# A change to a kernel

A Trainium2 kernel in Tile. Each change is traced through the code before it is run; then its result is given, and at the end why.

## The inputs

From the reference program:

~~~python
kernel_name = 'mk_conv_attn_hybrid_d2_conv_nchw128_096a44'
~~~

The reference program's inputs, by name, type and shape:

~~~text
x: float32 [32, 128, 56, 56]
L0_conv_dw_kernel: float32 [128, 1, 7, 7]
L0_conv_dw_bias: float32 [128]
L0_conv_ln_gamma: float32 [128]
L0_conv_ln_beta: float32 [128]
L0_conv_Wg: float32 [128, 8]
L0_conv_bg: float32 [8]
L0_conv_W1: float32 [8, 128, 512]
L0_conv_b1: float32 [8, 512]
L0_conv_W2: float32 [8, 512, 128]
L0_conv_b2: float32 [8, 128]
L0_conv_layer_scale: float32 [128, 1, 1]
L1_attn_w_qkv: float32 [128, 384]
L1_attn_b_qkv: float32 [384]
L1_attn_w_proj: float32 [128, 128]
L1_attn_b_proj: float32 [128]
L1_ffn_gate_w: float32 [64, 128]
L1_ffn_gate_b: float32 [64]
L1_ffn_weight1: float32 [64, 129, 512]
L1_ffn_weight2: float32 [64, 513, 128]
~~~

## The kernel

This version passes the check below. Parts that the changes do not touch are left out, as marked.

~~~python
from contextlib import ExitStack
import concourse.bass as bass
import concourse.tile as tile
from concourse import mybir
from concourse.masks import make_identity
from concourse._compat import with_exitstack
F32 = mybir.dt.float32
I32 = mybir.dt.int32
U32 = mybir.dt.uint32
AF = mybir.ActivationFunctionType
ALU = mybir.AluOpType
AX = mybir.AxisListType
PSUM = bass.MemoryType.PSUM
DRAM = bass.MemoryType.DRAM
P = 128
# ... lines 16 to 20 left out
def conv_attn_hybrid_kernel(
# ... lines 22 to 41 left out
    weight1: bass.AP,
    weight2: bass.AP,
    out: bass.AP,
):
    nc = tc.nc
    N, C, H, W = x.shape
    HW = H * W
    T = N * HW
# ... lines 50 to 54 left out
    GR = 16
# ... lines 56 to 61 left out
    E2 = gate_w.shape[0]
    FF2 = weight1.shape[2]
    NF2 = FF2 // P
    NK = N // 2
    NG = T // GT
    GPP = 2 * HW // GT
    TC = T // P
    assert C == P and N % 2 == 0 and (2 * HW) % GT == 0 and CAP % GR == 0 and E == 8
    assert T < 2**24 and ROWS < 2**24
    dram = ctx.enter_context(tc.tile_pool(name="dram", bufs=1, space=DRAM))
    conv_d = dram.tile([N, C, HW], F32, name="conv_d")
    t_d = dram.tile([T, C], F32, name="t_d")
    xb_d = dram.tile([ROWS, RW], F32, name="xb_d")
    t2_d = dram.tile([N, C, HW], F32, name="t2_d")
    mk_d = dram.tile([N, E2, HW], F32, name="mk_d")
    al_d = dram.tile([T], F32, name="al_d")
    fo_d = dram.tile([N, E2, C], F32, name="fo_d")
    band_d = dram.tile([C, KS * 2 * H], F32, name="band_d")
    const = ctx.enter_context(tc.tile_pool(name="const", bufs=1))
    ident = const.tile([P, P], F32, name="ident")
    make_identity(nc, ident)
    ones = const.tile([P, P], F32, name="ones")
    nc.vector.memset(ones, 1.0)
    turn = const.tile([C, C], F32, name="turn")
    root = float(C) ** -0.5
    nc.vector.tensor_scalar(turn, ident, (1.0 / C) / (1.0 - root), None, ALU.subtract)
    nc.vector.memset(turn[:, C - 1 : C], root)
    nc.gpsimd.affine_select(
        out=turn, in_=turn, pattern=[[0, C]], compare_op=ALU.not_equal, fill=root,
        base=1 - C, channel_multiplier=1,
    )
    most = const.tile([C, 1], F32, name="most")
    nc.vector.memset(most, 1.0)
    nc.gpsimd.affine_select(
        out=most, in_=most, pattern=[[0, 1]], compare_op=ALU.not_equal, fill=0.0,
# ... lines 97 to 103 left out
    def over(t, n):
        return t.unsqueeze(2).to_broadcast([t.shape[0], t.shape[1], n])
    def across(t, n):
        return t.unsqueeze(1).to_broadcast([t.shape[0], n, t.shape[1]])
    def segments(gl):
        got, t0 = [], gl * GT
        while t0 < (gl + 1) * GT:
            im = t0 // HW
            n = min((gl + 1) * GT, (im + 1) * HW) - t0
            got.append((im, t0 - im * HW, t0 - gl * GT, n))
# ... lines 114 to 149 left out
    def in_turn(works):
        works, going = iter(works), []
        while True:
            new = next(works, None)
            if new is not None:
                going.append(new)
# ... lines 156 to 159 left out
    HP = P // 2
    NB = N // 2
    WH, CH = W // 2, C // 2
# ... lines 163 to 165 left out
    assert H <= HP and N % 2 == 0 and W % 2 == 0 and NB * (WH + 1) * 4 <= 2048
    assert H % 2 == 0 and HH <= QP
    with tc.tile_pool(name="cv_c", bufs=1) as cc, tc.tile_pool(
        name="cv", bufs=3
    ) as cv, tc.tile_pool(name="cv_p", bufs=8, space=PSUM) as cvp:
        wt = cc.tile([C, KS, KS], F32, name="wt")
        nc.sync.dma_start(wt.rearrange("c a b -> c (a b)"), dw_kernel.rearrange("c o a b -> c (o a b)"))
        gp = cc.tile([C, KS, 2 * H], F32, name="gp")
# ... lines 174 to 177 left out
        bias = cc.tile([P, C], F32, name="bias")
        nc.sync.dma_start(bias, dw_bias.partition_broadcast(P))
        nbuf = 3
        bands = [cc.tile([P, KS, 2 * H], F32, name=f"band{i}") for i in range(nbuf)]
        turned_bands = [cc.tile([P, KS + NO, 2, QP], F32, name=f"br{i}") for i in range(nbuf)]
        xins = [cc.tile([P, N, WP], F32, name=f"xin{i}") for i in range(nbuf)]
# ... lines 184 to 188 left out
        def products(c, part):
# ... lines 190 to 193 left out
            for a in range(taps):
                for r in range(2):
                    rows = slice(r * HP, r * HP + H)
                    for b in range(2):
                        imgs = slice(b * NB, (b + 1) * NB)
                        if part < 2:
                            at_ = 2 * a + part
                            w_, m_ = at_, xi[rows, imgs, at_ : at_ + 2 * wide - 1 : 2]
                        else:
                            w_, m_ = (0, KS, KS + 1, KS + 2)[a], xs[rows, imgs, a : a + WH]
                        for i in range(2):
                            q = i * HP + b * QP
                            nc.tensor.matmul(
                                pss[r][q : q + QP], bt[rows, w_, i, :], m_,
                                start=(a == 0), stop=(a == taps - 1),
                                tile_position=(r * HP, q), skip_group_check=True,
# ... lines 210 to 212 left out
        for c in range(CH):
            bt, br, xi = bands[c % nbuf], turned_bands[c % nbuf], xins[c % nbuf]
            for r in range(2):
                rows, cr = slice(r * HP, r * HP + H), r * CH + c
                nc.sync.dma_start(
                    bt[rows].rearrange("p a b -> p (a b)")[:, :BL],
# ... lines 219 to 222 left out
                nc.sync.dma_start(
                    xi[rows, :, PAD : PAD + W], x[:, cr].rearrange("n h w -> h n w")
# ... lines 225 to 232 left out
            xs = sums_of_x[c] = cv.tile([P, N, WP // 2], F32, name="xs")
# ... lines 234 to 237 left out
            ot = cv.tile([P, NB, 2, W], F32, name="ot", bufs=3)
            for r in range(2):
                cr = r * CH + c
                ea = cv.tile([P, NB, WH], F32, name="ea", bufs=4)
                nc.scalar.copy(ea, evens[r])
                mine = slice(r * HP, (r + 1) * HP)
                for i in range(2):
                    of = slice(i * HP, (i + 1) * HP)
                    nc.vector.scalar_tensor_tensor(
                        ot[mine, :, i, 0::2], odds[r][of, :, :WH], bias[of, cr : cr + 1], ea[of],
# ... lines 248 to 252 left out
                for i in range(2):
                    of = slice(i * HP, (i + 1) * HP)
                    nc.vector.tensor_tensor(
                        ot[mine, :, i, 1::2], ea[of], odds[r][of, :, 1:], ALU.subtract
                    )
                for b in range(2):
                    q = r * HP + b * QP
                    nc.scalar.dma_start(
                        cview[cr][:, b * NB : (b + 1) * NB, :],
                        ot[q : q + HH].rearrange("p n i w -> p n (i w)"),
# ... lines 263 to 266 left out
    ch = chosen.enter_context(tc.tile_pool(name="ch", bufs=1))
# ... lines 268 to 272 left out
    NQ = 4
    NGR = CAP // GR + E
    NBIG = NGR // P
    NREST = NQ * (NGR - NBIG * P)
# ... lines 277 to 302 left out
    own = ch.tile([P, E], F32, name="own")
    nc.vector.tensor_scalar(own, count[:, :E], lanef[:, 0:1], None, ALU.is_equal)
# ... lines 305 to 316 left out
    before = tb.tile([P, P], F32, name="before")
# ... lines 318 to 336 left out
    HALF = 2.0**23
    key = pa_.tile([P, E, TC], F32, name="key")
    less = pa_.tile([P, 1], F32, name="less")
    nc.vector.memset(less, -HALF)
# ... lines 341 to 343 left out
    with tc.tile_pool(name="rt_c", bufs=1) as cc, tc.tile_pool(
        name="rt", bufs=6
    ) as rt, tc.tile_pool(name="rt_p", bufs=8, space=PSUM) as rtp:
# ... lines 347 to 349 left out
        gam = cc.tile([C, 1], F32, name="gam")
        nc.sync.dma_start(gam, ln_gamma.unsqueeze(1))
        nc.sync.dma_start(bet, ln_beta.unsqueeze(1))
        wg = cc.tile([C, E], F32, name="wg")
        nc.sync.dma_start(wg, Wg)
        bgt = cc.tile([P, E], F32, name="bgt")
        nc.sync.dma_start(bgt, bg.partition_broadcast(P))
        jm = cc.tile([C, C], F32, name="jm")
        nc.vector.tensor_scalar(jm, ident, 1.0 / C, None, ALU.subtract)
        raw = cc.tile([C, RO], F32, name="raw")
        nc.vector.tensor_copy(raw[:, :C], ident)
        nc.vector.tensor_copy(raw[:, C : C + C], turn)
        nc.vector.tensor_copy(raw[:, C + C :], wg)
        ps = rtp.tile([P, RO], F32, name="pa", tag="pc")
        nc.tensor.matmul(ps, bet.to_broadcast([C, P]), raw, start=True, stop=True)
# ... lines 365 to 367 left out
        ps = rtp.tile([P, RO], F32, name="pa", tag="pc")
        nc.tensor.matmul(ps, jm, raw, start=True, stop=True)
        nc.vector.tensor_copy(rw, ps)
        CE = C + E
        jl = cc.tile([C, CE], F32, name="jl")
# ... lines 373 to 377 left out
        pe, ve, ac, gp = (InOrder(e) for e in (nc.tensor, nc.vector, nc.scalar, nc.gpsimd))
        ss = cc.tile([P, TC], F32, name="ss")
# ... lines 380 to 405 left out
        def raws(c):
            ps, ts = banks.pop(c), tiles_of(c)
            ve.tensor_copy(lgs[:, ts.start : ts.stop, :], ps[:, : len(ts), C:])
            if c in sqs:
                ve.tensor_reduce(
                    ss[:, ts.start : ts.stop], sqs.pop(c), AX.X, ALU.add
                )
        def cols(u):
            return slice(u * UT, (u + 1) * UT)
# ... lines 415 to 423 left out
        def scaled(u):
# ... lines 425 to 429 left out
            gp.tensor_tensor(lg, lg, over(r, E), ALU.mult)
            gp.tensor_tensor(lg, lg, across(cb[:, C:], UT), ALU.add)
        def same(out, a, b):
            ve.tensor_tensor(out, a, over(b, E), ALU.is_equal)
# ... lines 434 to 463 left out
        def shares(u):
# ... lines 465 to 468 left out
            ve.tensor_scalar(p, p, 2.0 * HALF, None, ALU.mult)
        def keyed(u):
            w = unit(u, "rest")
            gp.tensor_tensor(w, w, over(unit(u, "i0"), E), ALU.mult)
# ... lines 473 to 485 left out
        for u in range(NU):
            for i, what in enumerate(stages):
                due.setdefault(-(-(u + 1) * UT // TB) + lag + apart * i, []).append((what, u))
        loaded, c = 0, 0
        while c < NC_ or due:
            while loaded < NG and loaded <= c * TB // GJ + ahead:
                load(loaded)
                loaded += 1
            for what, u in sorted(due.pop(c, ()), key=lambda w: w[1]):
# ... lines 495 to 502 left out
    with tc.tile_pool(name="sel", bufs=1) as se, tc.tile_pool(
        name="sel2", bufs=2
    ) as s2, tc.tile_pool(name="sel_p", bufs=2, space=PSUM) as sep:
# ... lines 506 to 509 left out
        pe, ve, ac, gp = (InOrder(e) for e in (nc.tensor, nc.vector, nc.scalar, nc.gpsimd))
# ... lines 511 to 545 left out
        def taken(b, h):
            up = s2.tile([P, 2, EH], F32, name=f"up{h}")
            ve.tensor_scalar(up, tots.pop(h), float(T - CAP), 2.0 ** (24 - b), ALU.is_le, ALU.mult)
            cut[h] = halves[:, h] if b == 24 else s2.tile([P, 2, EH], F32, name=f"cut{h}")
            gp.tensor_tensor(cut[h], up, under.pop(h), ALU.add)
# ... lines 551 to 568 left out
        for e in range(E):
# ... lines 570 to 584 left out
            eqs.append(eq)
# ... lines 586 to 620 left out
        ps = counted["ps"] = tbp.tile([P, JB, E], F32, name="gram", tag="tb")
# ... lines 622 to 626 left out
    def sets_placed(pe, ve):
        ps = counted.pop("ps")
        sized = tb.tile([P, JB, E], F32, name="sized")
        ve.tensor_tensor(sized, ps, over(place, E), ALU.mult)
# ... lines 631 to 633 left out
        ve.tensor_tensor(spread, over(own, E), across(part, E), ALU.mult)
        ps = tbp.tile([P, E, E], F32, name="sizes", tag="tb")
        pe.matmul(ps, ones, spread, start=True, stop=True)
# ... lines 637 to 658 left out
    def granules(pe, ve):
# ... lines 660 to 687 left out
        nthb = nth.unsqueeze(1).to_broadcast([P, E, NBLK])
        ve.tensor_tensor(
            far, nthb.unsqueeze(3).to_broadcast(b4),
            firsts[:, :, :E].unsqueeze(2).to_broadcast(b4), ALU.is_ge,
        )
        ve.tensor_tensor(far, far, steps.unsqueeze(2).to_broadcast(b4), ALU.mult)
# ... lines 694 to 707 left out
        def by_fill(t):
            return t.rearrange("p (i r) b -> p i (r b)", i=S // FW).unsqueeze(2).to_broadcast(f4)
# ... lines 710 to 712 left out
        ve.tensor_tensor(
            till, by_fill(size),
            count[:, :FQ].unsqueeze(1).unsqueeze(3).to_broadcast(f4), ALU.add,
# ... lines 716 to 719 left out
        ps = tbp.tile([P, S // FW], F32, name="ends", tag="tb")
        for i in range(S // FW):
            pe.matmul(
                ps[: FQ * FW, i : i + 1], till[:, i].rearrange("p a b -> p (a b)"), ident[:, 0:1],
# ... lines 724 to 726 left out
    with tc.tile_pool(name="sc_c", bufs=1) as cc, tc.tile_pool(
        name="sc", bufs=4
    ) as sc, tc.tile_pool(name="sc_p", bufs=2, space=PSUM) as scp:
        so_far = sc.tile([P, GJ + 1, S], F32, name="so_far")
        nc.vector.memset(so_far[:, GJ, :], 0.0)
        XS = 6
        outs_ = [cc.tile([P, GJ, 2, RW], F32, name=f"xs{i}") for i in range(XS)]
        adds = [cc.tile([P, GJ, 2, C], F32, name=f"add{i}") for i in range(3)]
        for ad in adds:
            nc.scalar.copy(ad[:, :, 0, :], across(cb[:, :C], GJ))
        def to_rows(d, idx, row):
# ... lines 738 to 745 left out
            if d:
                tc.declare_no_dep(s.ins, group="rows", reason="no two tokens have one row")
            tc.add_to_no_dep_group("rows", s.ins)
# ... lines 749 to 751 left out
        pe, ve, ac = (InOrder(e) for e in (nc.tensor, nc.vector, nc.scalar))
        def load(g):
            pr, gl = divmod(g, GPP)
            ct = cts[g] = sc.tile([C, GT], F32, name="ct", bufs=5)
            xg = xgs[g] = sc.tile([C, GT], F32, name="xg", bufs=5)
# ... lines 757 to 762 left out
        def sets(g):
            nonlocal so_far
            bits = sc.tile(e3, F32, name="bits", bufs=2)
# ... lines 766 to 768 left out
            mask = sc.tile([P, GJ], F32, name="mask", bufs=2)
            ve.tensor_reduce(mask, bits, AX.X, ALU.add)
            of = ofs[g] = sc.tile([P, GJ, S], F32, name="of")
            ve.tensor_tensor(
                of, over(mask, S), across(code.rearrange("p a b -> p (a b)"), GJ), ALU.is_equal
            )
            was, so_far = so_far, sc.tile([P, GJ + 1, S], F32, name="so_far")
# ... lines 776 to 781 left out
        def ranks(g):
            ps = nexts[g] = scp.tile([P, GJ, S], F32, name="ps")
            pe.matmul(ps, before, ofs[g], start=True, stop=False)
            pe.matmul(ps, ones, counts.pop(g)[:, :GJ, :], start=False, stop=g >= FIRST)
        def ranks_based(g):
            pe.matmul(nexts[g], ones, based, start=False, stop=True)
        def places(g):
            of = ofs.pop(g)
            ve.tensor_tensor(of, of, nexts.pop(g), ALU.mult)
            at_ = sc.tile([P, GJ], F32, name="at", bufs=2)
            ve.tensor_reduce(at_, of, AX.X, ALU.add)
            rds[g] = sc.tile([P, GJ], I32, name="rd", bufs=8)
# ... lines 794 to 796 left out
        def turn_x(g):
            xg, ad = xgs.pop(g), adds[g % 3]
            for j0, j1 in CHUNKS:
                ps = scp.tile([P, 4, C], F32, name="px", bufs=2)
                for j in range(j0, j1):
                    pe.matmul(ps[:, j - j0, :], by_tile(xg)[:, j, :], turn, start=True, stop=True)
                ac.copy(ad[:, j0:j1, 1, :], ps[:, : j1 - j0, :])
        def weights(g):
            gates = gated[g] = sc.tile(e3, F32, name="gates", bufs=3)
# ... lines 806 to 810 left out
        def tails(g):
            cols = slice(g * GJ, (g + 1) * GJ)
            xs, gates = outs_[g % XS], gated.pop(g)
            ve.tensor_tensor(gates, gates, over(share[:, cols], E), ALU.mult)
# ... lines 815 to 818 left out
        def rows(g, j0=0, j1=GJ):
# ... lines 820 to 835 left out
        def send(g):
            rd, xs = rds.pop(g), outs_[g % XS]
# ... lines 838 to 851 left out
        rows(0, 0, GJ - 1)
        done.add((rows, 0))
# ... lines 854 to 862 left out
        rows(0, GJ - 1, GJ)
        once(send, 0)
        for g in range(1, 4):
            all_of(
                (load, g + 2), (add_beta, g), (turn_x, g), (weights, g), (sets, g), (ranks, g),
                (tails, g), (rows, g), (places, g), (send, g),
            )
        for k in range(4, NG + 4):
            for back, what in (
                (-1, load), (0, sets), (3, tails), (1, ranks), (1, add_beta), (2, weights),
                (4, send), (3, rows), (2, places), (2, turn_x),
            ):
                once(what, k - back)
# ... lines 876 to 881 left out
    with tc.tile_pool(name="ex_w", bufs=2) as ew, tc.tile_pool(
        name="ex", bufs=3
    ) as exp, tc.tile_pool(name="ex_p", bufs=2, space=PSUM) as exps:
# ... lines 885 to 887 left out
        nc.vector.tensor_scalar(lsq, turn, lst, None, ALU.mult)
        def turned(src, dst):
            n = src.shape[1]
            ps = exps.tile([P, NF, P], F32, name="p_w", bufs=1)
            for f in range(n):
                pe.transpose(ps[:, f, :], src[:, f, :], ident)
            sT = ew.tile([C, NF, P], F32, name="wT")
            nc.scalar.copy(sT[:, :n, :], ps[:, :n, :])
# ... lines 896 to 899 left out
            nc.scalar.copy(dst, ps[:, :n, :])
            yield
        def gather(e, b):
            rows, n = (P, GR) if b < NBIG else (min(P, NREST - (b - NBIG) * P), GR // NQ)
            xs = exp.tile([P, GR, RW], F32, name="xe", bufs=5)
            gp.indirect_dma_start(
                out=xs[:rows, :n].rearrange("p r c -> p (r c)"),
                out_offset=None,
                in_=xb_d.rearrange("(g r) c -> g (r c)", r=n),
                in_offset=bass.IndirectOffsetOnAxis(ap=pi[:rows, e, b : b + 1], axis=0),
            )
            return xs, rows, n
# ... lines 912 to 924 left out
        def expert(e):
# ... lines 926 to 933 left out
            nc.sync.dma_start(b2r[:, 0, :], b2[e].partition_broadcast(P))
# ... lines 935 to 939 left out
            weights[e] = w1, b1t, w2, b2t[:, 0, :]
            yield from turned(w2r, w2)
            yield from turned(b2r, b2t)
        steps = []
        for i, (e, b) in enumerate(blocks):
            n = GR if b < NBIG else GR // NQ
            steps += [(i, e, s0) for s0 in range(0, n, SB)]
        def rows_in(k):
            i, e, s0 = steps[k]
            xa, rows, n = got[i]
            pt = exps.tile([C, SB, P], F32, name="ept")
            for j in range(SB):
                pe.transpose(pt[:, j, :rows], xa[:rows, s0 + j, :C], ident[:rows, :rows])
            xT = xTs[k] = exp.tile([C, SB, P], F32, name="xeT")
            nc.vector.tensor_copy(xT[:, :, :rows], pt[:, :, :rows])
        def hidden(k):
            i, e, s0 = steps[k]
            rows, xT, (w1, b1t) = got[i][1], xTs.pop(k), weights[e][:2]
            hT = hTs[k] = exp.tile([P, NF, SB, P], F32, name="hT")
            for f in range(NF):
                ph = exps.tile([P, SB, P], F32, name="ph", bufs=3)
                pe.matmul(
                    ph[:, :, :rows], w1[:, f * P : (f + 1) * P], xT[:, :, :rows],
                    start=True, stop=True,
                )
                nc.scalar.activation(
                    hT[:, f, :, :rows], ph[:, :, :rows], AF.Gelu, bias=b1t[:, f : f + 1]
                )
        def rows_out(k):
            i, e, s0 = steps[k]
            (xa, rows, n), hT, (w2, b2t) = got[i], hTs.pop(k), weights[e][2:]
            xs = xa[:, s0 : s0 + SB]
            py = exps.tile([P, SB, C], F32, name="py")
            for j in range(SB):
                for f in range(NF):
                    pe.matmul(
                        py[:rows, j, :], hT[:, f, j, :rows], w2[:, f, :],
                        start=(f == 0), stop=(f == NF - 1),
                    )
            ys = exp.tile([P, SB, C], F32, name="ys", bufs=10)
            nc.vector.tensor_tensor(ys[:rows], py[:rows], across(b2t, SB)[:rows], ALU.add)
            nc.vector.tensor_tensor(
                ys[:rows], ys[:rows],
                xs[:rows, :, C + 1 + e : C + 2 + e].to_broadcast([rows, SB, C]), ALU.mult,
            )
            for j in range(SB):
                s = gp.indirect_dma_start(
                    out=t_d,
                    out_offset=bass.IndirectOffsetOnAxis(ap=xs[:rows, j, C : C + 1].bitcast(I32), axis=0),
                    in_=ys[:rows, j, :],
                    in_offset=None,
                    bounds_check=T - 1,
                    oob_is_err=False,
                    compute_op=ALU.add,
                )
                if i % NBLK or s0 or j:
                    tc.declare_no_dep(s.ins, group=f"add{e}", reason="no token comes twice")
                tc.add_to_no_dep_group(f"add{e}", s.ins)
        expert(0)
        turning = expert_turned(0)
        for i in range(AHEAD):
            fetched(i)
        for k in range(-2, len(steps)):
            if k >= 0 and steps[k][2] == 0:
                fetched(steps[k][0] + AHEAD)
                if steps[k][0] % NBLK == 0 and steps[k][1] + 1 < E:
                    expert(steps[k][1] + 1)
            if k + 2 < len(steps):
                rows_in(k + 2)
            if 0 <= k + 1 < len(steps):
                hidden(k + 1)
            if k >= 0:
                if k == 0:
                    run(turning)
                rows_out(k)
            if k >= 0 and k + 6 < len(steps) and steps[k + 6][1] != steps[k + 5][1]:
                turning = expert_turned(steps[k + 6][1])
            next(turning, None)
# ... lines 1018 to 1023 stand in the diff
    NS = E2 // Q
    assert N * Q == P and 2 * NS <= 2 * E2
# ... lines 1026 to 1035 stand in the diff
        name="at", bufs=2
    ) as at, tc.tile_pool(name="at_p", bufs=2, space=PSUM) as atp:
        tc.keep_in_program_order(
            nc.scalar.preload_act_table_set("natural_log_exp_and_others")
        )
        def bank(name):
            return atp.tile([P, 4, P], F32, name=name, tag="tp", bufs=3)
        wr = at.tile([C, 3 * C], F32, name="wr", tag="lg", bufs=1)
        nc.sync.dma_start(wr, w_qkv)
        ps = bank("p_w")[:, :3, :].rearrange("p a c -> p (a c)")
        nc.tensor.matmul(ps, turn, wr, start=True, stop=True)
        wq = cc.tile([C, 3 * C], F32, name="wq")
        nc.vector.tensor_copy(wq, ps)
        nc.sync.dma_start(wq[C - 1 : C, :], b_qkv.partition_broadcast(1))
        nc.vector.tensor_scalar(wq[:, :C], wq[:, :C], float(C) ** -0.5, None, ALU.mult)
        wpr = big.tile([C, C], F32, name="wpr", tag="s", bufs=5)
        nc.sync.dma_start(wpr, w_proj)
        ps = bank("p_w")
        nc.tensor.transpose(ps[:, 0, :], wpr, ident)
        wpT = big.tile([C, C], F32, name="wpT", tag="ev", bufs=3)
        nc.vector.tensor_copy(wpT, ps[:, 0, :])
        ps = bank("p_w")
        nc.tensor.matmul(ps[:, 0, :], wpT, turn, start=True, stop=True)
        wp = cc.tile([C, C], F32, name="wp")
        nc.vector.tensor_scalar(wp, ps[:, 0, :], -1.0, None, ALU.mult)
        bpr = cc.tile([C, 1], F32, name="bpr")
        nc.sync.dma_start(bpr, b_proj.unsqueeze(1))
        gw = at.tile([E2, C], F32, name="gw", tag="pb", bufs=1)
        nc.sync.dma_start(gw, gate_w)
        gb = cc.tile([2 * E2, 1], F32, name="gb")
        for im in range(2):
            nc.sync.dma_start(gb[im * E2 : (im + 1) * E2, :], gate_b.unsqueeze(1))
        ps = bank("p_w")
        nc.tensor.transpose(ps[:, 0, :E2], gw, ident[:E2, :E2])
        gwr = cc.tile([C, E2], F32, name="gwr")
        nc.vector.tensor_copy(gwr, ps[:, 0, :E2])
        ps = bank("p_w")
        nc.tensor.matmul(ps[:, 0, :E2], turn, gwr, start=True, stop=True)
        gwT = cc.tile([C, E2 + 1], F32, name="gwT")
        nc.vector.tensor_scalar(gwT[:, :E2], ps[:, 0, :E2], most, None, ALU.mult)
        nc.vector.tensor_tensor(gwT[:, E2 :], turn[:, C - 1 : C], ident[:, C - 1 : C], ALU.subtract)
        ps = bank("p_w")
        nc.tensor.matmul(ps[:, 0, 0:1], turn, bpr, start=True, stop=True)
        bp = cc.tile([C, 1], F32, name="bp")
        nc.vector.tensor_copy(bp, ps[:, 0, 0:1])
        zTs = [cc.tile([C, GJ, P], F32, name=f"zT{i}") for i in range(2)]
        ls = cc.tile([P, GJ, 2, E2], F32, name="ls")
        nc.vector.memset(ls, 0.0)
        for i in range(2):
            nc.vector.memset(zTs[i], 1.0)
        pe, ve, sc, gp = (InOrder(e) for e in (nc.tensor, nc.vector, nc.scalar, nc.gpsimd))
        def squares(src, ss):
            sq = at.tile([P, C], F32, name="sq", bufs=2)
            sc.activation(sq[:, : C - 1], src[:, : C - 1], AF.Square, accum_out=ss)
        BETWEEN = 4
        sums_of, roots_of = {}, {}
        def sums_at(g, leaves):
            q = g if leaves else g - BETWEEN
            if q not in sums_of:
                sums_of[q] = at.tile([P, 2, GJ], F32, name="ss")
            return sums_of[q][:, 1 if leaves else 0]
        def there(q):
            return slice(0 if q + BETWEEN < NG else 1, 2 if q >= 0 else 1)
        def root_first(q):
            st = roots_of[q] = at.tile([P, 4, 2, GJ], F32, name="st", bufs=12)
            of = there(q)
            v, y = st[:, 0, of], st[:, 1, of]
            sc.activation(
                v, sums_of.pop(q)[:, of], AF.Identity, bias=eps[:, 1:2], scale=1.0 / C
            )
            sc.activation(y, v, AF.Ln)
            sc.activation(y, y, AF.Exp, scale=-0.5)
        def root_step(q):
            st = roots_of.pop(q)
            v, y, a, r = (st[:, i, there(q)] for i in range(4))
            gp.tensor_tensor(a, v, y, ALU.mult)
            gp.tensor_tensor(a, a, y, ALU.mult)
            gp.tensor_scalar(a, a, -0.5, 1.5, ALU.mult, ALU.add)
            gp.tensor_tensor(r, y, a, ALU.mult)
            if q >= 0:
                us[q].append(st[:, 3, 1])
# ... lines 1117 to 1121 left out
        def over_queries(t):
            return heads(t).rearrange("p h j -> p j h").unsqueeze(3).to_broadcast(sh)
        def tile_parts(gl):
            got = []
            for im, px, col, n in segments(gl):
                c, end = col, col + n
                while c < end:
                    if c % P == 0 and end - c >= P:
                        k = (end - c) // P
                        got.append((im, c // P, c // P + k, slice(0, P)))
                        c += k * P
                    else:
                        k = min(end, (c // P + 1) * P) - c
                        got.append((im, c // P, c // P + 1, slice(c % P, c % P + k)))
# ... lines 1136 to 1147 left out
        def ends(n):
            kx = kvs[n, "x"] = at.tile([P, 2, 2, NH], F32, name="kx", bufs=2)
# ... lines 1150 to 1152 left out
        def pivots(n):
            kx = kvs.pop((n, "x"))
            c = pivot[n] = at.tile([P, 2, C], F32, name="c", bufs=2)
# ... lines 1156 to 1158 left out
            for x, y, i0, i1 in parts:
                gp.tensor_tensor(
                    c[:, i0:i1].rearrange("p n (h i) -> p n h i", i=HD),
                    qs_[x][:, 0, y : y + i1 - i0].rearrange("p n (h i) -> p n h i", i=HD),
                    kx[:, 0, i0:i1].unsqueeze(3).to_broadcast([P, i1 - i0, NH, HD]), ALU.mult,
                )
            gp.tensor_tensor(
                c.rearrange("p n (h i) -> p n h i", i=HD),
                c.rearrange("p n (h i) -> p n h i", i=HD),
                kx[:, 1].unsqueeze(3).to_broadcast([P, 2, NH, HD]), ALU.add,
            )
        def offsets(n):
            s = ss_[n] = big.tile(sh, F32, name="s", bufs=5)
            kv = kvs[n - n % 2][:, n % 2]
            c = pivot[n - n % 2][:, n % 2]
            ve.tensor_tensor(
                s, over_queries(kv[:, 0]), heads(c).unsqueeze(1).to_broadcast(sh), ALU.subtract
            )
        def scores(n):
            g, j = divmod(n, GJ)
            s3 = ss_[n].rearrange("p j h i -> p j (h i)")
            gp.tensor_tensor(
                s3, s3, qs_[g][:, 1, j].unsqueeze(1).to_broadcast([P, HD, C]), ALU.mult
            )
        def exps(n):
            sc.activation(ss_[n], ss_[n], AF.Exp)
        def values(n):
            ev = evs[n] = big.tile(sh, F32, name="ev", bufs=3)
            kv = kvs[n - n % 2][:, n % 2]
            ve.tensor_tensor(ev, ss_[n], over_queries(kv[:, 1]), ALU.mult)
        def sums(t, out):
            for j in range(HD):
                pe.matmul(
                    out, t[:, j].rearrange("p h i -> p (h i)"), ident,
                    start=(j == 0), stop=(j == HD - 1), is_transpose=True,
                )
        def sums_s(n):
            if n % 2 == 0:
                sms[n] = atp.tile([C, 2, 2, P], F32, name="sm")
            sums(ss_.pop(n), sms[n - n % 2][:, n % 2, 0, :])
        def sums_ev(n):
            sums(evs.pop(n), sms[n - n % 2][:, n % 2, 1, :])
        def inverse_first(n):
            r = rs[n] = at.tile([C, 2, P], F32, name="r")
            sc.activation(r, sms[n][:, :, 0, :], AF.Ln)
            sc.activation(r, r, AF.Exp, scale=-1.0)
        def quotients(n):
            r, sm = rs.pop(n), sms[n]
            ve.tensor_tensor(sm, sm, r.unsqueeze(2).to_broadcast([C, 2, 2, P]), ALU.mult)
        def products(n):
            w = ws[n] = at.tile([C, 2, P], F32, name="w")
            sc.copy(w, sms[n][:, :, 1, :])
        def corrected(n):
            sm, w = sms.pop(n), ws.pop(n)
            (g, j), (g1, j1) = divmod(n, GJ), divmod(n + 1, GJ)
            for x, y in ((g, j), (g1, j1)):
                if y == 0:
                    oTs[x] = at.tile([C, GJ, P], F32, name="oT")
            if g == g1:
                parts = [(oTs[g][:, j : j + 2, :], slice(0, 2))]
            else:
                parts = [(oTs[g][:, j : j + 1, :], slice(0, 1)), (oTs[g1][:, j1 : j1 + 1, :], slice(1, 2))]
            for to, i in parts:
                ve.scalar_tensor_tensor(to, sm[:, i, 0, :], -2.0, w[:, i], ALU.add, ALU.mult)
        def load(g):
            tr = trs[g] = at.tile([P, GJ, C], F32, name="tr", bufs=5)
# ... lines 1225 to 1229 left out
        def head_scale(g, j0, j1):
            if j0 == 0:
                zrs[g] = at.tile([P, GJ, C], F32, name="zr", bufs=1)
            for j in range(j0, j1):
                sc.activation(
                    zrs[g][:, j, :], trs[g][:, j, :], AF.Copy, scale=roots[g][:, j : j + 1]
                )
        held = {}
        def head_turn(g, j0, j1):
            ps = held["x", g, j0] = bank("p_x")
            for j in range(j0, j1):
                pe.transpose(ps[:, j - j0, :], zrs[g][:, j, :], ident)
        def head_turned(g, j0, j1):
            ps = held.pop(("x", g, j0))
            sc.copy(zTs[g % 2][: C - 1, j0:j1, :], ps[: C - 1, : j1 - j0, :])
        def head_query(g, j0, j1):
            ps = held["q", g, j0] = bank("p_q")
# ... lines 1247 to 1250 left out
        def head_queries(g, j0, j1):
            if j0 == 0:
                qs_[g] = at.tile([P, 2, GJ, C], F32, name="q")
            ps = held.pop(("q", g, j0))
            sc.copy(qs_[g][:, 1, j0:j1, :], ps[:, : j1 - j0, :])
            above = qs_[g][:, 0, j0:j1, :]
            sc.activation(above, ps[:, : j1 - j0, :], AF.Relu)
            sc.activation(above, above, AF.Sign)
        def tail_sum(g, j0, j1):
            ps = held["t", g, j0] = bank("pp")
            pe.matmul(
                ps[:, : j1 - j0, :], wp, oTs[g][:, j0:j1, :], start=True, stop=False,
                skip_group_check=True,
            )
            for j in range(j0, j1):
                pe.matmul(
                    ps[:, j - j0, :], trs[g][:, j, :], ident, start=False, stop=(j == j1 - 1),
                    is_transpose=True, skip_group_check=True,
                )
        def tail_summed(g, j0, j1):
            pr, gl = divmod(g, GPP)
            if j0 == 0:
                t2s[g] = at.tile([C, GT], F32, name="t2")
            t2, ps = t2s[g], held.pop(("t", g, j0))
            sc.activation(by_tile(t2)[:, j0:j1, :], ps[:, : j1 - j0, :], AF.Identity, bias=bp)
            if j1 == GJ:
                for im, px, col, n in segments(gl):
                    nc.sync.dma_start(t2_d[2 * pr + im, :, px : px + n], t2[:, col : col + n])
        def tail_row(g, j0, j1):
            ps = held["u", g, j0] = bank("p_u")
            for j in range(j0, j1):
                pe.transpose(ps[:, j - j0, :], by_tile(t2s[g])[:, j, :], ident)
        def tail_rows(g, j0, j1):
            if j0 == 0:
                us[g] = [at.tile([P, GJ, C], F32, name="u", bufs=9)]
            u, ss = us[g][0], sums_at(g, True)
            ps = held.pop(("u", g, j0))
            sc.copy(u[:, j0:j1, :], ps[:, : j1 - j0, :])
# ... lines 1289 to 1296 left out
        def tail_scale(g, k0, k1):
            ps, r = held["l", g], us[g][1]
            for im, j0, j1, p in tile_parts(g % GPP):
                for j in range(max(j0, k0), min(j1, k1)):
                    sc.activation(
                        ls[p, j, im, :], ps[p, j, :E2], AF.Copy, scale=r[p, j : j + 1]
                    )
            if k1 == GJ:
                al = held["a", g] = at.tile([P, GJ], F32, name="al", bufs=2)
                sc.copy(al, ps[:, :, E2])
                del held["l", g]
        def tail_turn(g, j0, j1):
            ps = held["g", g, j0] = bank("p_g")
            for j in range(j0, j1):
                pe.transpose(
                    ps[:, j - j0, :], ls[:, j].rearrange("p a e -> p (a e)"), ident
                )
            if j1 == GJ:
                pe.transpose(ps[:GJ, 3, :], held.pop(("a", g)), ident)
        def tail_turned(g, j0, j1):
            pr, gl = divmod(g, GPP)
            if gl == 0 and j0 == 0:
                lgt[pr] = at.tile([2 * E2, HW], F32, name="lg", bufs=1)
            ps = held.pop(("g", g, j0))
            for im, px, col, n in segments(gl):
                c0, c1 = max(col, j0 * P), min(col + n, j1 * P)
                if c0 < c1:
                    e = slice(im * E2, (im + 1) * E2)
                    sc.activation(
                        lgt[pr][e, px + c0 - col : px + c1 - col],
                        ps.rearrange("p j t -> p (j t)")[e, c0 - j0 * P : c1 - j0 * P],
                        AF.Identity, bias=gb[e, :],
                    )
            if j1 == GJ:
                aT = at.tile([GJ, P], F32, name="aT", bufs=2)
                sc.copy(aT, ps[:GJ, 3, :])
                nc.sync.dma_start(
                    al_d[g * GT : (g + 1) * GT].rearrange("(j p) -> j p", p=P), aT
                )
        def choose(pr):
            lg = lgt.pop(pr)
            m8 = at.tile([2 * E2, 8], F32, name="fm8")
            ve.max(m8, lg)
            sm = at.tile([2 * E2, 3], F32, name="fsm")
# ... lines 1341 to 1343 left out
            pb = at.tile([2 * E2, HW], F32, name="pb", bufs=1)
            sc.activation(pb, lg, AF.Exp, bias=sm[:, 0:1], accum_out=sm[:, 1:2])
# ... lines 1346 to 1351 left out
            sc.activation(pb, pb, AF.Copy, scale=sm[:, 2:3])
# ... lines 1353 to 1355 left out
            nc.sync.dma_start(mk_d[2 * pr : 2 * pr + 2].rearrange("n e t -> (n e) t"), pb)
# ... lines 1357 to 1359 left out
            for im in range(2):
                px = 0
                for gl in range(GPP):
                    for im_, j0, j1, p in tile_parts(gl):
                        if im_ == im:
                            parts.append((im, gl, j0, j1, p, px))
                            px += (j1 - j0) * (p.stop - p.start)
            if pr == N // 2 - 1:
# ... lines 1368 to 1389 left out
        def part_turn(pb, part):
            im, gl, j0, j1, p, px = part
            e, pn = slice(im * E2, (im + 1) * E2), p.stop - p.start
            ps = atp.tile([P, GJ, E2], F32, name="cm", tag="tp", bufs=3)
            for j in range(j1 - j0):
                pe.transpose(
                    ps[:pn, j, :], pb[e, px + j * pn : px + (j + 1) * pn], ident[e, e]
                )
            return ps
        def part_turned(pr, ps, part, tag="mT", bufs=1):
            im, gl, j0, j1, p, px = part
            r, nj, pn = us[pr * GPP + gl][1], j1 - j0, p.stop - p.start
            mT = at.tile([P, GJ, E2], F32, name="mT", tag=tag, bufs=bufs)
            if p.start:
                sc.copy(mT[p, :nj], ps[:pn, :nj])
            for j in range(nj):
                sc.activation(
# ... lines 1407 to 1412 left out
            u = us[pr * GPP + gl][0]
            for j in range(j1 - j0):
                pe.matmul(
                    ps, u[p, j0 + j, :], mT[p, j, :], start=first and j == 0,
                    stop=last and j == j1 - j0 - 1,
                )
        def in_turn_parts(pr, pb, parts):
            ahead = part_turn(pb, parts[0])
            for i, part in enumerate(parts):
                im, px = part[0], part[-1]
                if px == 0:
                    ps = atp.tile([P, E2], F32, name="acc", tag="kv", bufs=3)
                mT = part_turned(pr, ahead, part, "oT", 2)
                if i + 1 < len(parts):
                    ahead = part_turn(pb, parts[i + 1])
                done = i + 1 == len(parts) or parts[i + 1][0] != im
                part_sum(pr, ps, mT, part, px == 0, done)
                if done:
                    ve.tensor_copy(pT[:, :, 2 * pr + im], ps)
                yield
        first, last, whole = (0, 4), (4, GJ), ()
        places = [
            (-43, load, whole),
            (-27, head_squares, (0, 2)), (-26, head_squares, (2, 4)),
            (-25, head_squares, (4, 6)), (-24, head_squares, (6, GJ)),
            (-15, head_scale, (0, 2)), (-14, head_scale, (2, 4)), (-13, head_scale, (4, GJ)),
            (-11, head_turn, first), (-10, head_turn, last),
            (-9, head_turned, first), (-8, head_turned, last),
            (-8, head_query, first), (-7, head_query, last),
            (-6, head_queries, first), (-5, head_queries, last),
            (25, tail_sum, first), (26, tail_sum, last),
            (27, tail_summed, first), (28, tail_summed, last),
            (28, tail_row, first), (29, tail_row, last),
            (30, tail_rows, first), (31, tail_rows, last),
            (37, tail_logits, whole),
            (39, tail_scale, first), (40, tail_scale, last),
            (44, tail_turn, first), (47, tail_turn, last),
            (46, tail_turned, first), (49, tail_turned, last),
        ]
        ROOT = 32
        CHOICE = 50
        takes = (head_turned, head_queries, tail_summed, tail_rows, tail_scale, tail_turned)
        work = {}
        for g in range(NG):
            for place, what, of in places:
                work.setdefault(2 * g * GJ + place, []).append((what, (g, *of)))
        for q in range(-BETWEEN, NG):
            work.setdefault(2 * q * GJ + ROOT, []).append((root_first, (q,)))
            work.setdefault(2 * q * GJ + ROOT + 3, []).append((root_step, (q,)))
        for todo in work.values():
            todo.sort(key=lambda w: w[0] not in takes)
        choices = {2 * ((pr + 1) * GPP - 1) * GJ + CHOICE: pr for pr in range(N // 2)}
        choosing = []
        def group_work(place):
            for what, of in work.pop(place, ()):
                what(*of)
            if place in choices:
                choosing.append(choose(choices.pop(place)))
            if choosing and next(choosing[0], run) is run:
                choosing.pop(0)
        def tile_work(k, back, what, every=1):
            n = k - back
            if 0 <= n < NT and n % every == 0:
                what(n)
        k = -22
        while k < NT or work or choosing or choices:
            tile_work(k, 5, inverse_first, 2)
            tile_work(k, 6, products, 2)
            tile_work(k, -1, ends, 2)
            tile_work(k, 0, offsets)
            tile_work(k, -1, pivots, 2)
            tile_work(k, 0, scores)
            tile_work(k, -2, keys, 2)
            tile_work(k, 3, sums_ev)
            group_work(2 * k)
            tile_work(k, 1, exps)
            tile_work(k, 6, corrected, 2)
            tile_work(k, 2, values)
# ... lines 1491 to 1533 stand in the diff
                nc.tensor.matmul(
                    ph[q * N : (q + 1) * N], pTb[:, i * Q + q, :], w1[:, q, :],
                    start=True, stop=True, tile_position=(0, q * N), skip_group_check=True,
                )
            h = fp.tile([P, FF2], F32, name="fh")
            nc.scalar.copy(h, ph)
            pt = fps.tile([P, NF2, P], F32, name="p_ft", tag="p_t", bufs=2)
            for f in range(NF2):
                nc.tensor.transpose(pt[:, f, :], h[:, f::NF2], ident)
            hT = fp.tile([P, NF2, P], F32, name="fhT")
            nc.vector.tensor_tensor(
                hT.rearrange("p f (q n) -> p f q n", q=Q),
                pt.rearrange("p f (q n) -> p f q n", q=Q),
                hb[:, :, i * Q : (i + 1) * Q].unsqueeze(3).to_broadcast([P, NF2, Q, N]),
                ALU.add,
# ... lines 1549 to 1562 stand in the diff
        for n in range(0, N, N // 4):
# ... lines 1564 to 1582 stand in the diff
    "L0_conv_Wg", "L0_conv_bg", "L0_conv_W1", "L0_conv_b1", "L0_conv_W2", "L0_conv_b2",
    "L0_conv_layer_scale", "L1_attn_w_qkv", "L1_attn_b_qkv", "L1_attn_w_proj",
    "L1_attn_b_proj", "L1_ffn_gate_w", "L1_ffn_gate_b", "L1_ffn_weight1", "L1_ffn_weight2",
]
def kernel(**inputs):
    import numpy as _np
    import concourse.bacc as _bacc
    import concourse.tile as _tile
    from concourse import mybir as _mybir
    from concourse.bass_utils import run_bass_kernel_spmd as _run
    nc = _bacc.Bacc("TRN2", target_bir_lowering=False, num_devices=1)
    arrays, args = {}, []
    for name in _INS:
        a = _np.ascontiguousarray(inputs[name])
        arrays[f"in_{name}_dram"] = a
        args.append(nc.dram_tensor(f"in_{name}_dram", a.shape, _mybir.dt.from_np(a.dtype), kind="ExternalInput").ap())
    shape = arrays["in_x_dram"].shape
    args.append(nc.dram_tensor("out_0_dram", shape, _mybir.dt.float32, kind="ExternalOutput").ap())
    with _tile.TileContext(nc) as tc:
        conv_attn_hybrid_kernel(tc, *args)
    r = _run(nc, [arrays], core_ids=[0])
    return r.results[0]["out_0_dram"]
~~~

## The check

Each version is built for the chip and then run in the instruction-level simulator with its race detector on. The run must end, and the outputs must be finite and agree with the reference within bounds. A version can fail by a data race, a semaphore race, a deadlock, NaN or inf, wrong values, a read of memory that it has not written, or a refusal by the build. The simulator fills memory that was never written with NaN and refuses most reads of bytes that still belong to an earlier tile. Tile gives a tile its slot at its first write; tiles of one tag take their slots in the order in which the code first writes them, while other ready work may be reordered; a deadlock over slots is found when the kernel is built. The race detector takes semaphore waits and drains, with what follows from them, as order. Queue order serves between TensorE's matmuls and transposes, except in the row-tile case below; on another engine it does not order a compute instruction's write after an earlier compute instruction's read, whatever the distance. It also counts as data races, when nothing orders them, two engines on one PSUM bank and 32-partition quadrant, reads included; two matmuls from different row tiles of one tiling mode into one bank and quadrant; and two Pool instructions in which different Q7 cores both read or both write the same 16 partitions, the cores being counted from each operand's start partition. A wait on an engine's compute instruction covers its earlier compute instructions. Most reads of SBUF or PSUM bytes last written under another tensor's name are refused, padding included.

## Change 1, to the kernel above

~~~diff
--- before.py
+++ after.py
@@ -1018,6 +1018,8 @@
     chosen.close()
     keep = ctx.enter_context(tc.tile_pool(name="keep", bufs=1))
     pT = keep.tile([C, E2, N], F32, name="pT")
+    hb = keep.tile([P, NF2, E2], F32, name="hb")
+    back = keep.tile([C, C], F32, name="back")
     NT = NG * GJ
     FAR = -3.0e38
     Q = 4
@@ -1026,10 +1028,14 @@
     largest = ExitStack()
     big = largest.enter_context(tc.tile_pool(name="big", bufs=1))
     fw1s, fw2s = {}, {}
-    def fetch(i):
+    def fetch_first(i):
         e = slice(i * Q, (i + 1) * Q)
         fw1s[i] = big.tile([C, Q, FF2], F32, name="fw1", tag="s", bufs=5)
         nc.sync.dma_start(fw1s[i], weight1[e, :C, :].rearrange("e c f -> c e f"))
+    def fetch(i):
+        e = slice(i * Q, (i + 1) * Q)
+        if i not in fw1s:
+            fetch_first(i)
         fw2s[i] = big.tile([P, Q, NF2, C], F32, name="fw2", tag="ev", bufs=3)
         nc.sync.dma_start(fw2s[i], weight2[e, :FF2, :].rearrange("e (p f) o -> p e f o", f=NF2))
     with tc.tile_pool(name="at_c", bufs=1) as cc, tc.tile_pool(
@@ -1491,43 +1497,46 @@
             tile_work(k, 5, quotients, 2)
             tile_work(k, 2, sums_s)
             group_work(2 * k + 1)
+            if k == NT // 2 + 3:
+                rows = at.tile([E2, FF2], F32, name="hbr", tag="zr", bufs=1)
+                nc.sync.dma_start(rows, weight1[:, C, :])
+                ve.tensor_scalar(back, turn, most, None, ALU.mult)
+            if k == NT // 2 + 5:
+                ps = bank("p_hb")
+                for f in range(NF2):
+                    pe.transpose(ps[:, f, :E2], rows[:, f::NF2], ident[:E2, :E2])
+                sc.copy(hb, ps[:, :NF2, :E2])
             if k == NT + 4:
                 for i in range(3):
                     fetch(i)
+                fetch_first(3)
+                fetch_first(4)
             k += 1
     with tc.tile_pool(name="f_c", bufs=1) as cc, tc.tile_pool(
         name="f", bufs=2
     ) as fp, tc.tile_pool(name="f_p", bufs=1, space=PSUM) as fps, tc.tile_pool(
         name="o", bufs=2
     ) as op:
-        hb = cc.tile([P, NF2, E2], F32, name="hb")
-        rows = cc.tile([E2, FF2], F32, name="hbr")
-        nc.sync.dma_start(rows, weight1[:, C, :])
-        ps = fps.tile([P, NF2, E2], F32, name="p_hb", tag="p_t", bufs=2)
-        for f in range(NF2):
-            nc.tensor.transpose(ps[:, f, :], rows[:, f::NF2], ident[:E2, :E2])
-        nc.vector.tensor_copy(hb, ps)
-        ob = cc.tile([P, NS, C], F32, name="ob")
-        for q in range(Q):
-            nc.sync.dma_start(
-                ob[q * N : (q + 1) * N],
-                weight2[q::Q, FF2, :].partition_broadcast(N),
-            )
+        ob = cc.tile([Q, NS, C], F32, name="ob")
+        nc.sync.dma_start(ob, weight2[:, FF2, :].rearrange("(s q) c -> q s c", q=Q))
+        own = cc.tile([Q, P], F32, name="own")
+        nc.vector.tensor_copy(own.rearrange("e (q n) -> e q n", n=N), over(ident[:Q, :Q], N))
         outF = cc.tile([E2 + 1, N, C], F32, name="outF")
-        nc.vector.memset(outF[E2 : E2 + 1, :, : C - 1], -root / (1.0 - root))
-        nc.vector.memset(outF[E2 : E2 + 1, :, C - 1 :], 1.0)
-        back = cc.tile([C, C], F32, name="back")
-        nc.vector.tensor_scalar(back, turn, most, None, ALU.mult)
+        nc.gpsimd.memset(outF[E2 : E2 + 1, :, : C - 1], -root / (1.0 - root))
+        nc.gpsimd.memset(outF[E2 : E2 + 1, :, C - 1 :], 1.0)
         pTb = cc.tile([C, E2, N], F32, name="pTb")
         EB = 512 // N
-        for i in range(0, E2, EB):
+        def pooled_back(i):
             ps = fps.tile([P, EB, N], F32, name="p_b", tag="p_t", bufs=2)
             nc.tensor.matmul(ps, back, pT[:, i : i + EB, :], start=True, stop=True)
             nc.vector.tensor_copy(pTb[:, i : i + EB, :], ps)
+        pooled_back(0)
         so = cc.tile([P, NS, C], F32, name="so")
         for i in range(NS):
-            if i not in fw1s:
+            if i not in fw2s:
                 fetch(i)
+            if (i + 1) % (EB // Q) == 0 and (i + 1) * Q < E2:
+                pooled_back((i + 1) * Q)
             w1, w2 = fw1s.pop(i), fw2s.pop(i)
             ph = fps.tile([P, FF2], F32, name="p_fh", bufs=2)
             for q in range(Q):
@@ -1549,14 +1558,17 @@
             )
             nc.scalar.activation(hT, hT, AF.Gelu)
             po = fps.tile([P, C], F32, name="p_fo", bufs=1)
+            nc.tensor.matmul(
+                po, own, ob[:, i, :], start=True, stop=False, skip_group_check=True
+            )
             for f in range(NF2):
                 for q in range(Q):
                     nc.tensor.matmul(
                         po[q * N : (q + 1) * N], hT[:, f, q * N : (q + 1) * N], w2[:, q, f, :],
-                        start=(f == 0), stop=(f == NF2 - 1), tile_position=(0, q * N),
+                        start=False, stop=(f == NF2 - 1), tile_position=(0, q * N),
                         skip_group_check=True,
                     )
-            nc.vector.tensor_tensor(so[:, i, :], po, ob[:, i, :], ALU.add)
+            nc.vector.tensor_copy(so[:, i, :], po)
             nc.scalar.dma_start(
                 fo_d.rearrange("n (s q) c -> s q n c", q=Q)[i], so[:, i, :]
             )
@@ -1564,19 +1576,47 @@
             nc.scalar.dma_start(
                 outF[:E2, n : n + N // 4, :], fo_d[n : n + N // 4].rearrange("n e c -> e n c")
             )
-        OC = 448
+        OC, HALF = 392, HW // 2
+        loaded = {}
+        def rows_of(n, h0, h1, mk, t2):
+            nc.sync.dma_start(mk[:E2], mk_d[n][:, h0:h1])
+            nc.sync.dma_start(
+                mk[E2 : E2 + 1], al_d[n * HW + h0 : n * HW + h1].unsqueeze(0)
+            )
+            nc.sync.dma_start(t2, t2_d[n][:, h0:h1])
+            loaded.setdefault(n, []).append((h0, h1, mk, t2))
+        def load_image(n):
+            if n in (2, 3):
+                for h in range(2):
+                    mk, t2 = (
+                        big.tile(
+                            [p, HALF], F32, name=w,
+                            tag="ev" if (n, h, w) in late else "s",
+                            bufs=3 if (n, h, w) in late else 5,
+                        )
+                        for p, w in ((E2 + 1, "mkh"), (C, "toh"))
+                    )
+                    rows_of(n, h * HALF, (h + 1) * HALF, mk, t2)
+            elif n < N:
+                mk = op.tile([E2 + 1, HW], F32, name="mk")
+                t2 = op.tile([C, HW], F32, name="to")
+                rows_of(n, 0, HW, mk, t2)
+        late = {(3, 0, "toh"), (3, 1, "mkh"), (3, 1, "toh")}
+        for n in range(4):
+            load_image(n)
         for n in range(N):
-            mk = op.tile([E2 + 1, HW], F32, name="mk")
-            nc.sync.dma_start(mk[:E2], mk_d[n])
-            nc.sync.dma_start(mk[E2 : E2 + 1], al_d[n * HW : (n + 1) * HW].unsqueeze(0))
-            t2 = op.tile([C, HW], F32, name="to")
-            nc.sync.dma_start(t2, t2_d[n])
             ot = op.tile([C, HW], F32, name="oo", bufs=2)
-            for c0 in range(0, HW, OC):
-                ps = fps.tile([C, OC], F32, name="p_o", bufs=3)
-                nc.tensor.matmul(ps, outF[:, n, :], mk[:, c0 : c0 + OC], start=True, stop=True)
-                nc.vector.tensor_tensor(ot[:, c0 : c0 + OC], t2[:, c0 : c0 + OC], ps, ALU.add)
+            for h0, h1, mk, t2 in loaded.pop(n):
+                for c0 in range(h0, h1, OC):
+                    ps = fps.tile([C, OC], F32, name="p_o", bufs=3)
+                    mine = slice(c0 - h0, c0 - h0 + OC)
+                    nc.tensor.matmul(ps, outF[:, n, :], mk[:, mine], start=True, stop=True)
+                    nc.vector.tensor_tensor(ot[:, c0 : c0 + OC], t2[:, mine], ps, ALU.add)
             nc.scalar.dma_start(out[n].rearrange("c h w -> c (h w)"), ot)
+            if n < 2:
+                load_image(n + 4)
+            elif n > 3:
+                load_image(n + 2)
     largest.close()
 _INS = [
     "x", "L0_conv_dw_kernel", "L0_conv_dw_bias", "L0_conv_ln_gamma", "L0_conv_ln_beta",
~~~

### Trace

1. Hunks in order.
- H1: `hb` [P,NF2,E2] and `back` [C,C] move to pool `keep`.
- H2: `fetch` is split; `fetch_first` takes tag "s" (bufs 5), `fw2` tag "ev" (bufs 3).
- H3a: in the attention loop, `rows` on tag "zr" (bufs 1), the `back` write, transposes into `bank("p_hb")` (tag "tp"), `sc.copy(hb, ...)`, `fetch_first(3)`, `fetch_first(4)`.
- H3b: `ob` becomes [Q,NS,C]; new `own` [Q,P]; `outF` memsets go to GpSimd; `pooled_back` is interleaved; the fetch test is on `fw2s`.
- H4: a bias matmul opens `po`; tiled matmuls get `start=False`; a copy replaces the add.
- H5: OC 448 to 392; images 2 and 3 load as halves into tags "s" and "ev"; prefetch order changes.

2. Shapes. `N * Q == P` gives N = 32, EB = 16, EB // Q = 4. `outF` has E2 + 1 partitions and `gb` 2·E2, so E2 ≤ 64; `memset(outF[E2 : E2 + 1...` suits E2 = 64, NS = 16. `first, last = (0, 4), (4, GJ)` with `ps[:GJ, 3, :]` free in the last chunk gives GJ = 7, GT = 896. GT divides 2·HW, 448 divides HW, `us` bufs 9 covers GPP: HW = 3136, GPP = 7 fits. Then NG = 112, NT = 784, HALF = 1568 = 4·392. GJ itself is set by lines left out.

3. Tag "zr": does `rows` land inside the life of a `zr` tile? k = NT//2 + 3 = 395, after `group_work(790)` and `(791)`. Group g starts at place 14g. `zr` of g is written at 14g−15..−13 and read by `head_turn` at 14g−11, −10. g = 57: base 798, written 783..785, last read 788. g = 58: base 812, first write 797 (k = 398, odd place). `rows` is read at k = 397, after place 795. Code order on the one slot: zr57 (783–788), rows (791–795), zr58 (797). No overlap, so every release precedes the next first write in code order.

4. Size of `rows`: FF2·4 bytes per partition. `ph` [P,FF2] is one matmul output, so FF2 ≤ 512, at most 2048 B against `zr`'s 7·128·4 = 3584 B. The tag does not grow. `rows[:, f::NF2]` reads only what the DMA wrote.

5. Tag "tp" (3 slots) at k = 397, after place 795. Held banks: relative to 14g, 795 is −3 for g = 57 (all head banks popped by −5), 11 for 56, 25 for 55 (`tail_sum` first, held to 27), 39 for 54 (`tail_logits` bank, 37 to 40, its allocation left out), 53 for 53 (popped at 49). That is at most two, and `p_hb` is the third, read at once by `sc.copy`. Does `choose` hold one? Choices sit at 14·(7pr+6)+50 = 98pr+134; pr = 6 gives 722, pr = 7 gives 820; 795 is 73 places after the first, and the printed `in_turn_parts` is reached near `if pr == N // 2 - 1`. At 796 `tail_sum` last needs a slot: `p_hb` is freed by a copy already ahead in ACT order.

6. `p_hb` contents. `ps[:, f, :E2]` for f < NF2 ≤ 4 is written on all 128 partitions (`rows[:, f::NF2]` has P columns); `ps[:, :NF2, :E2]` reads exactly these. ScalarE may read PSUM. `back` comes from `turn` and `most` in `const`, written at the top; both `hb` and `back` live in `keep`, which outlasts the attention pools. Growth is 512 B plus at most 1024 B per partition during attention; the total cannot be formed from the printed lines.

7. Prefetch at k = NT+4. The last `sums_s` is n = 783 at k = 785, the last `sums_ev` at k = 786, so all "s" and "ev" tiles have their readers traced by k = 788. fw1 0..4 fill five "s" slots, fw2 0..2 three "ev" slots. In the loop, i = 3, 4: `i not in fw2s`, `fetch` finds `fw1s[i]` and loads only fw2; fw2[3] takes the slot of fw2[0], read in trip 0. i = 5: both load, fw1[5] after fw1[0]. i = 15 likewise. Each popped key was set.

8. `pooled_back`. Trip i reads `pTb[:, i*Q+q, :]`, columns 4i..4i+3. `pooled_back(0)` covers 0..15 (trips 0–3). i = 3 calls (16), i = 7 (32), i = 11 (48); i = 15 gives 64, not < E2, skipped. Each block is written one trip before use. Tag "p_t" serves `p_b` and `p_ft`, each consumed before the next; PSUM banks are 2+2+1+3 = 8 as before.

9. `own` and `ob`. `own[e, q·N+n] = ident[e,q]`, a broadcast read of `ident[:4,:4]`. `ob[q,s,:] = weight2[s·Q+q, FF2, :]`, the same row as the old `weight2[q::Q]`. Then `own.T @ ob[:, i, :]` puts expert iQ+q's bias on partitions q·32..q·32+31, matching the removed add. The name shadows the earlier `own`, whose pool closed with `chosen.close()`.

10. Accumulation in `po`. The Trainium skill, PSUM page, states that a first matmul clears the bits of the bank on the quadrants it writes and sets them for its columns, and later ones add where set. The bias matmul writes all 128 partitions × 128 columns with `start=True`, so the four column tiles with `start=False` add. Are these different row tiles in one bank? The bias matmul has K = 4 from partition 0, the others `tile_position=(0, q * N)`: all at row 0, and with different tile shapes. Queue order serves; the same page says matmuls complete in program order. With bufs 1, the next `start=True` waits for `tensor_copy(so...)` through the slot release.

11. GpSimd memsets. `outF` is SBUF, legal for GpSimd. Both write partition 64, disjoint columns, both starting at partition E2, so the same core counts for both; the different-core rule is not met between these two. The matmul read of `outF` is a tracked dependency.

12. Output loads. n = 0, 1 use the two `mk` and `to` slots. The generator unpacks both tiles. Image 2: four "s" tiles; image 3: mkh(0) on "s", the three in `late` on "ev". Totals five and three, equal to the bufs; they wait only on fw1[11..15] and fw2[13..15], read earlier in code. Each is 6272 B per partition; "s" tiles hold HD·128·4 B (8192 B at HD = 16, `sh` is left out) and fw1 holds 16·FF2 B, so growth is nil or small.

13. Order of later loads. After n = 0, 1: images 4, 5 into freed slots. n = 2, 3: none. n = 4: image 6; n = 29: 31; n = 30, 31: 32, 33 fail `n < N`. Every `loaded.pop(n)` is filled, and each load follows the last read of its slot's tenant. Chunks: 8×392 for whole images, 4×392 per half, `mine` ends at 1568; `ot` is fully written. 392 fp32 fits one bank.

14. Weighing. No printed line yields a fault. Riskiest is `rows` borrowing the single "zr" slot, closed by `NT // 2 + 3` and `+ 5` falling between places 788 and 797; next the third "tp" bank, then SBUF space, which cannot be summed. The forecast is a pass.

Verdict before the run: it passes the check (chance of passing: 77 in 100).

### Result

The version passed the check. It also gave the right result on a Trainium2 chip.

## Why change 1 passed

A near version deadlocked:

~~~text
DeadlockException: Deadlock detected!
Tile tr_64294 (needed by I-64295, InstDMACopy from kernel.py::1231) is waiting for a slot of tag 'tr' (without tag= or offset=, a tile's tag is its name) of pool 'at' (bufs=5); all of that tag's slots are held by tr_61817, tr_62316, tr_62823, tr_63307, tr_63791.
Tile u_63895 (needed by I-63896, InstTensorCopy from kernel.py::135) is waiting for a slot of tag 'u' (without tag= or offset=, a tile's tag is its name) of pool 'at' (bufs=9); all of that tag's slots are held by hbr_63863, u_59953, u_60435, u_60944, u_61439, u_61915, u_62420, u_62926, u_63404.
[cut]
~~~

From that version to this one:

~~~diff
--- before.py
+++ after.py
@@ -1498,9 +1498,9 @@
             tile_work(k, 2, sums_s)
             group_work(2 * k + 1)
-            if k == NT // 2:
-                rows = at.tile([E2, FF2], F32, name="hbr", tag="u", bufs=9)
+            if k == NT // 2 + 3:
+                rows = at.tile([E2, FF2], F32, name="hbr", tag="zr", bufs=1)
                 nc.sync.dma_start(rows, weight1[:, C, :])
                 ve.tensor_scalar(back, turn, most, None, ALU.mult)
-            if k == NT // 2 + 8:
+            if k == NT // 2 + 5:
                 ps = bank("p_hb")
                 for f in range(NF2):
~~~

The rule comes from the message and the code's `bufs` counts: a tile that borrows a tag keeps its slot until its last reader, and the tag's next tile waits while all of that tag's slots are held.

The near version wrote `rows` with `tag="u", bufs=9` at `k == NT // 2` (after place 785, with GJ = 7 and NT = 784 inferred) and read it at `+ 8` (after place 801). `tail_rows` first writes `u` at place 14g+30, which is 786 for g = 54. The message lists hbr_63863 and eight `u` tiles in the nine slots, with u_63895 waiting: the loop needs all nine there, and the passing kernel leaves them all to `u`. The waiting copy is the first write of `u`, `sc.copy(u[:, j0:j1, :], ...)` in `tail_rows`. It holds up the later `sc` instructions if `InOrder`, whose lines are left out, keeps them in code order. The transposes that free `hbr` likely stand behind TensorE work that needs that stream. The wait of tr_64294 likely follows, since `tail_sum` frees `tr`. The build gave no program.

Here `tag="zr", bufs=1` with `NT // 2 + 3` and `NT // 2 + 5` puts the life of `rows` between places 791 and 796. `head_turn` last reads group 57's `zr` at 788, and `head_scale` first writes group 58's at 797, so the slot is idle. Tag "zr" with the old offsets would span 797 and likely deadlock too (not run).

The trace in hindsight. The forecast was right. Step 3 decided it; 788, 791, 795 and 797 recount correctly.

Step 2 inferred GJ = 7, which left-out lines set; the id order hbr_63863, u_63895 fits places 785 and 786.

Step 5 guessed that `choose` holds no "tp" bank at 795. The eight `u` tiles still held at 786 (groups 46 to 53) suggest that pair 6 was still being read, so its count of two rested on left-out lines. Steps 6 and 12 left SBUF space unsummed.

The pass settles the "tp" slots, the space, and the detector's view of the bias matmul into `po`; the chip run gave right values.

To carry over. When a one-off tile borrows a tag inside a software-pipelined loop, count the tag's live tiles at every first write between the borrower's write and its last read. Where live tiles plus the borrower exceed `bufs`, the new tile waits, and the wait is a deadlock when every release that could free a slot stands behind the waiting write.
